# A change to a kernel

A Trainium2 kernel in Tile for eight cores. Each change is traced through the code before it is run; then its result is given, and at the end why.

## The inputs

From the reference program:

~~~python
kernel_name = 'mk_adaln_d1_jaxref_r8_ee359a'
~~~

The reference program's inputs, by name, type and shape, before any split over the cores:

~~~text
L0_attn_x: bfloat16 [4, 256, 512]
L0_attn_Wq: bfloat16 [512, 512]
L0_attn_Wk: bfloat16 [512, 128]
L0_attn_Wv: bfloat16 [512, 128]
L0_attn_Wo: bfloat16 [512, 512]
L0_ffn_w12: bfloat16 [1024, 512]
L0_ffn_b12: bfloat16 [1024]
L0_ffn_w3: bfloat16 [512, 512]
L0_ffn_b3: bfloat16 [512]
L0_c: bfloat16 [4, 512]
L0_wmod: bfloat16 [512, 3072]
~~~

## The kernel

This version passes the check below.

~~~python
import numpy as np
import ml_dtypes
import concourse.bass as bass
from concourse import mybir
from concourse.libnrt import (
    TRN2_NUM_CORES_PER_NODE,
    PhysicalAddress,
    get_dma_mask_from_physical,
    logical_to_physical_core_id,
)
A = mybir.ActivationFunctionType
O = mybir.AluOpType
BF = mybir.dt.bfloat16
F32 = mybir.dt.float32
CORES = ("core_a", "core_b", "hbm")
GROUPS = [list(range(8))]
def input_shard_spec():
    return {
        "L0_attn_x": (("core_a", "core_b"), None, None),
        "L0_ffn_w12": (CORES, None),
        "L0_ffn_w3": (CORES, None),
        "L0_wmod": (None, CORES),
    }
def _consts():
    inv = 1.0 / 10000.0 ** (np.arange(0, 16, 2) / 16.0)
    rot = np.zeros((128, 128), np.float32)
    for j in range(4):
        b = 32 * j
        for r in range(8):
            for a, c in ((r, r), (r + 24, r), (r + 8, r + 8), (r + 16, r + 8),
                         (r + 8, r + 16), (r + 16, r + 16), (r, r + 24), (r + 24, r + 24)):
                rot[b + a, b + c] = 1.0
    perm = np.zeros((2, 128, 256), np.float32)
    rest = np.zeros((2, 128, 256 + 128 + 128), np.float32)
    for h in range(2):
        order = [np.arange(64) + 64 * blk for blk in (h, 1 - h, 3 - h, 2 + h)]
        t0 = np.concatenate(order[:2])
        t1 = np.concatenate(order[2:])
        tok = np.concatenate([t0, t1])
        ang = tok[None, :] * inv[:, None]
        cos, sin = np.cos(ang), np.sin(ang)
        rest[h, :, 0:256] = np.tile(np.concatenate([cos, cos, sin, -sin], 0), (4, 1))
        for k, t in enumerate((t0, t1)):
            perm[h, t - 128 * k, 128 * k + np.arange(128)] = 1.0
            rest[h, :, 256 + 64 * k:320 + 64 * k] = t[:, None] <= t[None, :64]
        rest[h, :, 384:512] = rot
    return perm.astype(ml_dtypes.bfloat16), rest.astype(ml_dtypes.bfloat16)
def kernel(tc, ins, outs):
    E = mybir.EngineType
    with (
        tc.sbuf_pool(name="sb", bufs=1) as sb,
        tc.psum_pool(name="ps", bufs=1) as ps,
        tc.manual_schedule(engines={E.PE, E.Activation, E.DVE, E.Pool, E.SP}),
    ):
        _body(tc, ins, outs, sb, ps)
def _body(tc, ins, outs, sb, ps):
    nc = tc.nc
    E = mybir.EngineType
    pe, dve, act, pool, sp = nc.tensor, nc.vector, nc.scalar, nc.gpsimd, nc.sync
    ins = {k: v[tuple(slice(None) for _ in v.shape)] for k, v in ins.items()}
    x, out = ins["L0_attn_x"], outs[0][:, :, :]
    cperm, crest = _consts()
    cperm = nc.inline_tensor(cperm, name="adaln_perm")
    crest = nc.inline_tensor(crest, name="adaln_rest")
    def T(name, shape, dt=BF, **kw):
        return sb.tile(shape, dt, name=name, **kw)
    def S(name, dt=F32):
        return ps.tile([128, 2, 512 if dt is F32 else 1024], dt, tag="S", bufs=2, name=name)
    def OB(name, shape, dt=F32):
        return ps.tile(list(shape), dt, tag="o", bufs=2, name=name)
    def TB(name, shape, dt=F32):
        return ps.tile(list(shape), dt, tag="t", bufs=2, name=name)
    ones = T("ones", [128, 512])
    onef = T("onef", [128, 1], F32)
    eps = T("eps", [128, 1], F32)
    vz = T("vz", [128, 2, 8, 48])
    oz = T("oz", [128, 48])
    every = [T(f"every{b}", [128, 7, 512]) for b in range(1)]
    ident = T("ident", [128, 128])
    sel = T("sel", [8, 8, 128])
    c16 = T("c16", [16, 128])
    wm = T("wm", [128, 4, 384])
    xt = [T(f"x{k}", [128, 512]) for k in range(2)]
    pmt = T("pmt", [128, 256])
    cst = T("cst", [128, 512])
    wk = T("wk", [128, 4, 128])
    wv = T("wv", [128, 4, 128])
    wq = [T(f"wq{s}", [128, 4, 256]) for s in range(2)]
    wo = T("wo", [128, 4, 512])
    w12s = T("w12s", [128, 512])
    w3s = T("w3s", [64, 512])
    b12 = T("b12", [1, 1024])
    b3 = T("b3", [1, 512])
    kp = "(c p) f -> p c f"
    wmd = ins["L0_wmod"].rearrange(kp, p=128)
    wqd = ins["L0_attn_Wq"].rearrange(kp, p=128)
    sp.dma_start(out=c16[:], in_=ins["L0_c"].rearrange("b (c p) -> (b c) p", p=128))
    sp.dma_start(out=xt[0][:], in_=x[0, 0:128, :])
    sp.dma_start(out=xt[1][:], in_=x[0, 128:256, :])
    sp.dma_start(out=wm[:, 0:2], in_=wmd[:, 0:2])
    sp.dma_start(out=wm[:, 2:4], in_=wmd[:, 2:4])
    pid = sp.partition_id()
    h01 = pid % 2
    sp.dma_start(out=pmt[:], in_=cperm[bass.ds(h01, 1), :, :].rearrange("o p f -> (o p) f"))
    sp.dma_start(out=wq[0][:], in_=wqd[:, :, 0:256])
    act.preload_act_table_set("exp_and_others")
    rope = cst[:, 0:256]
    mask = [cst[:, 256:320], cst[:, 320:384]]
    rotP = cst[:, 384:512]
    perm = [pmt[:, 0:128], pmt[:, 128:256]]
    dve.memset(ones[:], 1.0)
    pool.affine_select(out=ident[:], in_=ones[:, 0:128], pattern=[[-1, 128]], compare_op=O.is_equal,
                       fill=0.0, base=0, channel_multiplier=1)
    pool.memset(eps[:], 1e-5)
    pool.memset(onef[:], 1.0)
    pool.memset(vz[:], 0.0)
    pool.memset(oz[:], 0.0)
    pool.memset(oz[:, 16:32], 1.0)
    pool.tensor_copy(sel[:], ident[0:8, 0:8].unsqueeze(2).to_broadcast([8, 8, 128]))
    pool.memset(every[0][:], 0.0)
    early = S("early")
    def warm(n, cols=512):
        for _ in range(n):
            pe.matmul(early[:, 0, 0:cols], ones[:, 0:128], ones[:, 0:cols], start=True, stop=True)
    warm(4)
    th = T("th", [16, 128], F32)
    sc16 = T("sc16", [16, 128])
    sct = T("sct", [128, 4, 4])
    act.activation(th[:], c16[:], A.Tanh, scale=0.5)
    act.preload_act_table_set("natural_log_exp_and_others")
    act.dma_start(out=wk[:], in_=ins["L0_attn_Wk"].rearrange(kp, p=128))
    dve.scalar_tensor_tensor(sc16[:], th[:], 1.0, c16[:], op0=O.add, op1=O.mult)
    warm(1, 192)
    pct = TB("pct", (128, 16), BF)
    pe.transpose(pct[:], sc16[:], ident[0:16, 0:16])
    mv = [T(f"mv{k}", [128, 2], F32) for k in range(3)]
    rs = [T(f"rs{k}", [128, 1], F32) for k in range(3)]
    hn = [T(f"hn{k}", [128, 512]) for k in range(2)]
    def stats(k, srcs):
        st = T(f"st{k}", [128, len(srcs), 6], F32)
        for i, src in enumerate(srcs):
            dve.bn_stats(st[:, i, :], src)
        dve.bn_aggr(mv[k][:], st[:].rearrange("p n s -> p (n s)"))
    def rstd(k):
        act.activation(rs[k][:], mv[k][:, 1:2], A.Ln, bias=eps[:, 0:1])
        act.activation(rs[k][:], rs[k][:], A.Exp, scale=-0.5)
    def norm_x(k):
        dve.tensor_scalar(hn[k][:], xt[k][:], mv[k][:, 0:1], rs[k][:, 0:1], op0=O.subtract, op1=O.mult)
    stats(0, [xt[0][:]])
    dve.tensor_copy(sct[:], pct[:].rearrange("p (b c) -> p c b", b=4))
    rstd(0)
    stats(1, [xt[1][:]])
    norm_x(0)
    warm(3)
    pm = TB("pm", (128, 3, 4))
    def pm_mm(k):
        for j in range(3):
            pe.matmul(pm[:, j, :], wm[:, k, 128 * j:128 * (j + 1)], sct[:, k, :], start=k == 0 and j == 0, stop=k == 3,
                      skip_group_check=True)
    pm_mm(0)
    pm_mm(1)
    pm_mm(2)
    pm_mm(3)
    warm(1)
    act.activation(rs[1][:], mv[1][:, 1:2], A.Ln, bias=eps[:, 0:1])
    wk2 = T("wk2", [128, 4, 8, 2, 16])
    wk5 = wk[:].rearrange("p c (g d) -> p c g d", g=8)
    msend = T("msend", [128, 8, 3], F32)
    for h in range(2):
        act.activation(msend[:].rearrange("p (b h) j -> p b h j", h=2)[:, :, h, :],
                       pm[:].rearrange("p j b -> p b j"), A.Copy, scale=0.5)
    act.activation(rs[1][:], rs[1][:], A.Exp, scale=-0.5)
    norm_x(1)
    dve.tensor_copy(wk2[:], wk5.unsqueeze(3).to_broadcast([128, 4, 8, 2, 16]))
    act.copy(cst[0:1, 0:1], msend[0:1, 0, 0:1])
    sp.dma_start(out=cst[:], in_=crest[bass.ds(h01, 1), :, :].rearrange("o p f -> (o p) f"))
    sp.dma_start(out=wq[1][:], in_=wqd[:, :, 256:512])
    sp.dma_start(out=wv[:], in_=ins["L0_attn_Wv"].rearrange(kp, p=128))
    sp.dma_start(out=w12s[:], in_=ins["L0_ffn_w12"])
    sp.dma_start(out=w3s[:], in_=ins["L0_ffn_w3"])
    wod = ins["L0_attn_Wo"].rearrange("(s a i d) f -> s i a d f", s=2, a=8, i=2, d=16)
    for s in range(2):
        for i in range(2):
            sp.dma_start(out=wo[:, 2 * s + i, :], in_=wod[s, i])
    sp.dma_start(out=b12[:], in_=ins["L0_ffn_b12"].unsqueeze(0))
    sp.dma_start(out=b3[:], in_=ins["L0_ffn_b3"].unsqueeze(0))
    modr = T("modr", [128, 8, 3], F32)
    with tc.collective(replica_groups=GROUPS, shared_outs=[modr[:]], sems=1) as cc:
        (recv,) = cc.sems
        inc = cc.remote_dma_broadcast_einops(modr[:], msend[:], remote_sem=recv, rearrange="R p S f -> S p R f")
        cc.wait_inc(recv, inc, acquire=[modr[:]])
    mod = modr[:].rearrange("p r j -> p (r j)")
    sa, ca, ga, sb_, cb, gb = (mod[:, 4 * i:4 * i + 4] for i in range(6))
    wq2 = T("wq2", [128, 4, 2, 4, 4, 2, 16])
    wq6 = [w[:].rearrange("p c (j i d) -> p c i j d", j=4, i=4) for w in wq]
    wkd = wk2[:].rearrange("p c (s j) a d -> p c s (j a d)", s=2)
    wqd_ = wq2[:].rearrange("p c s i j a d -> p c s i (j a d)")
    def dupq(eng, c, s):
        eng.tensor_copy(wq2[:, c, s], wq6[s][:, c].unsqueeze(3).to_broadcast([128, 4, 4, 2, 16]))
    phT = [OB("phT", (128, 2, 256), BF) for _ in range(2)]
    phf = [phT[f // 2][:, f % 2, :] for f in range(4)]
    for k in range(2):
        for f in range(4):
            pe.transpose(phf[f][:, 128 * k:128 * (k + 1)], hn[k][:, 128 * f:128 * (f + 1)], perm[k])
        warm(1, 256)
    warm(1, 256)
    ca1 = T("ca1", [128, 4], F32)
    hT = T("hT", [128, 4, 256])
    dve.tensor_scalar(ca1[:], ca, 1.0, None, op0=O.add)
    cb1 = T("cb1", [128, 4], F32)
    sg = T("sg", [128, 2, 4], F32)
    ab = T("ab", [128, 2, 4], F32)
    gc = T("gc", [128, 8])
    gT = T("gT", [8, 128])
    gbc = []
    gab = mod.rearrange("p (k f) -> p k f", f=4)[:, 2:6:3, :]
    def mod_h(eng, f):
        if eng is act:
            act.activation(hT[:, f, :], phf[f], A.Identity, scale=ca1[:, f:f + 1], bias=sa[:, f:f + 1])
        else:
            dve.tensor_scalar(hT[:, f, :], phf[f], ca1[:, f:f + 1], sa[:, f:f + 1], op0=O.mult, op1=O.add)
    def gate_rows(n, where):
        pg = where("pg", (128, 512))
        for f in range(4):
            pe.matmul(pg[:, 128 * f:128 * (f + 1)], sel[:, 4 * n + f, :], gT[:], start=True, stop=True)
        g = T(f"gbc{n}", [128, 512])
        gbc.append(g)
        return lambda: act.copy(g[:], pg[:])
    mod_h(dve, 0)
    mod_h(act, 2)
    mod_h(dve, 1)
    mod_h(act, 3)
    dve.tensor_scalar(sg[:], gab, 0.0, 0.5, op0=O.is_ge, op1=O.subtract)
    dupq(pool, 1, 0)
    dupq(dve, 0, 0)
    dve.tensor_tensor(ab[:], gab, sg[:], op=O.mult)
    dupq(dve, 2, 0)
    dve.scalar_tensor_tensor(gc[:].rearrange("p (k f) -> p k f", k=2), ab[:], 0.125, sg[:], op0=O.max, op1=O.mult)
    dupq(pool, 3, 0)
    pool.tensor_scalar(cb1[:], cb, 1.0, None, op0=O.add)
    kcs = T("kcs", [128, 2, 256])
    krT = T("krT", [128, 2, 256])
    qT = [T(f"qT{s}", [128, 4, 128]) for s in range(2)]
    qown = hT[:].rearrange("p c (k t) -> p c k t", k=2)[:, :, :, 0:64]
    rq = rope.rearrange("p (k t) -> p k t", k=2)[:, :, 0:64].unsqueeze(1).to_broadcast([128, 2, 2, 64])
    pk = [None, None]
    pq = [[None, None], [None, None]]
    forder = (0, 2, 1, 3)
    zorder = (0, 1, 2, 3)
    def k_mm(s):
        pk[s] = OB("pk", (128, 256))
        for n, c in enumerate(forder):
            pe.matmul(pk[s][:], wkd[:, c, s], hT[:, c, :], start=n == 0, stop=n == 3)
    def k_rope(s):
        dve.tensor_tensor(kcs[:, s, :], pk[s][:], rope, op=O.mult)
    def k_rot(s):
        pr = OB("pr", (128, 256))
        pe.matmul(pr[:], rotP, kcs[:, s, :], start=True, stop=True)
        if s:
            dve.tensor_copy(krT[:, s, :], pr[:])
        else:
            act.copy(krT[:, s, :], pr[:])
    def q_mm(s, b, ap):
        for i in range(2):
            for n, c in enumerate(forder):
                pe.matmul(ap[:, 128 * i:128 * i + 128].rearrange("p (k t) -> p k t", k=2), wqd_[:, c, s, 2 * b + i],
                          qown[:, c], start=n == 0, stop=n == 3)
        pq[s][b] = ap
    def q_rope(s, b):
        dve.tensor_tensor(qT[s][:, 2 * b:2 * b + 2, :].rearrange("p i (k t) -> p i k t", k=2),
                          pq[s][b].rearrange("p (i k t) -> p i k t", i=2, k=2), rq, op=O.mult)
    k_mm(0)
    k_rope(0)
    pqa = S("pqa")
    q_mm(0, 0, pqa[:, 0, 0:256])
    pgt = TB("pgt", (8, 128), BF)
    pe.transpose(pgt[:], gc[:], ident[:])
    dve.tensor_scalar(gT[:], pgt[:], 4.0, None, op0=O.mult)
    q_rope(0, 0)
    k_rot(0)
    q_mm(0, 1, early[:, 1, 0:256])
    q_rope(0, 1)
    gate_rows(0, TB)()
    k_mm(1)
    k_rope(1)
    et = {}
    oT = T("oT", [128, 2, 256])
    oL = [None, None]
    lnl = T("lnl", [128, 2, 256], F32)
    def scores0(u):
        s, j0 = divmod(2 * u, 4)
        t0 = S("t0")
        for d in range(2):
            j = j0 + d
            r = slice(32 * j, 32 * j + 32)
            pe.matmul(t0[:, d, :], krT[r, s, 0:128], qT[s][r], start=True, stop=True, tile_position=(32 * j, 0))
        e0 = T("e0", [128, 8, 128], bufs=4)
        act.activation(e0[:].rearrange("p (d i) t -> p d (i t)", d=2), t0[:], A.Exp, scale=0.25)
        et[u] = [e0]
    def scores1(u):
        s, j0 = divmod(2 * u, 4)
        t1 = [TB("t1", (128, 256)) for _ in range(2)]
        for d in range(2):
            j = j0 + d
            r = slice(32 * j, 32 * j + 32)
            pe.matmul(t1[d][:], krT[r, s, 128:256], qT[s][r, :, 64:128], start=True, stop=True,
                      tile_position=(32 * j, 0))
        e1 = T("e1", [128, 8, 64], bufs=4)
        for d in range(2):
            act.activation(e1[:, 4 * d:4 * d + 4, :].rearrange("p i t -> p (i t)"), t1[d][:], A.Exp, scale=0.25)
        et[u].append(e1)
    def mask0(u):
        e0 = et[u][0]
        dve.tensor_tensor(e0[:, :, 0:64], e0[:, :, 0:64], mask[0].unsqueeze(1).to_broadcast([128, 8, 64]), op=O.mult)
    def mask1(u):
        e1 = et[u][1]
        dve.tensor_tensor(e1[:], e1[:], mask[1].unsqueeze(1).to_broadcast([128, 8, 64]), op=O.mult)
    def pvs(u):
        e0, e1 = et[u]
        s, j0 = divmod(2 * u, 4)
        if oL[s] is None:
            oL[s] = OB("oL", (128, 2, 256))
        for kt in range(2):
            for hh in range(2):
                z = slice(16 - 16 * hh, 48 - 16 * hh)
                for w in range(2):
                    for d in range(2):
                        j = j0 + d
                        o = oL[s][32 * j:32 * j + 32, w, :].rearrange("p (i q) -> p i q", i=2)
                        i0 = 4 * d + 2 * hh
                        rhs = e1[:, i0:i0 + 2, :] if kt else e0[:, i0:i0 + 2, :]
                        lhsT = oz[:, z] if w else vz[:, kt, 4 * s + j, z]
                        pe.matmul(o[:, :, 64:128] if kt else o, lhsT, rhs, start=kt == 0 and hh == 0 and w == 0,
                                  stop=kt == 1 and hh == 1, tile_position=(0, 32 * j), skip_group_check=True)
    def norm(s):
        rl = T("rl", [128, 256], F32, bufs=2)
        act.activation(lnl[:, s, :], oL[s][:, 1, :], A.Ln)
        for i in range(2):
            c = slice(128 * i, 128 * i + 128)
            act.activation(rl[:, c], lnl[:, s, c], A.Exp, scale=-1.0)
            dve.tensor_tensor(oT[:, s, c], oL[s][:, 0, c], rl[:, c], op=O.mult)
    wog = T("wog", [128, 4, 512])
    w3g = T("w3g", [128, 4, 512])
    b3g = T("b3g", [1, 512])
    for c in range(2):
        dupq(pool, c, 1)
    scores0(0)
    dupq(dve, 2, 1)
    dupq(dve, 3, 1)
    scores1(0)
    scores0(1)
    k_rot(1)
    pv = OB("pv", (128, 2, 128))
    for k in range(2):
        for c in range(4):
            pe.matmul(pv[:, k, :], hT[:, c, 128 * k:128 * (k + 1)], wv[:, c, :], start=c == 0, stop=c == 3)
    dve.tensor_copy(vz[:, :, :, 16:32], pv[:].rearrange("p k (g d) -> p k g d", g=8))
    pq1 = [OB("pq1", (128, 256)) for _ in range(2)]
    q_mm(1, 0, pq1[0][:])
    q_mm(1, 1, pq1[1][:])
    gate_mm = gate_rows(1, OB)
    mask0(0)
    q_rope(1, 0)
    q_rope(1, 1)
    scores1(1)
    gate_mm()
    pw = OB("pw", (128, 768), BF)
    for c in range(4):
        pe.transpose(pw[:, 128 * c:128 * (c + 1)], w12s[:, 128 * c:128 * (c + 1)], ident[:])
    for c in range(4):
        pe.transpose(pw[:, 512 + 64 * c:512 + 64 * (c + 1)], w3s[:, 128 * c:128 * (c + 1)], ident[0:64, 0:64])
    for c in range(2):
        pool.tensor_tensor(wog[:, c, :], wo[:, c, :], gbc[0][:], op=O.mult)
    wsend = T("wsend", [128, 768])
    mask1(0)
    scores0(2)
    dve.tensor_copy(wsend[:], pw[:])
    scores1(2)
    mask0(1)
    pvs(0)
    mask1(1)
    scores0(3)
    wall = T("wall", [128, 8, 768])
    with tc.collective(replica_groups=GROUPS, shared_outs=[wall[:]], sems=1) as cc:
        (recv,) = cc.sems
        inc = cc.remote_dma_broadcast_einops(wall[:], wsend[:], remote_sem=recv, repeat="R p f -> S p R f")
        cc.wait_inc(recv, inc, acquire=[wall[:]])
    w12T = wall[:, :, 0:512].rearrange("p r (c m) -> p r c m", c=4)
    w3T = wall[:, :, 512:768].rearrange("p r (c n) -> p r c n", c=4)
    for c in range(2, 4):
        pool.tensor_tensor(wog[:, c, :], wo[:, c, :], gbc[0][:], op=O.mult)
    def w3_gate(eng, c):
        eng.tensor_tensor(w3g[:, c, :].rearrange("p (r n) -> p r n", r=8), w3T[:, :, c, :],
                          gbc[1][:].rearrange("p (r n) -> p r n", r=8), op=O.mult)
    w3_gate(pool, 0)
    w3_gate(pool, 1)
    pvs(1)
    mask0(2)
    scores1(3)
    mask1(2)
    px = [TB("px", (128, 256)) for _ in range(2)]
    def x_mm(px):
        for b in range(2):
            pe.matmul(px[b][0:64, :], perm[0][:, 0:64], xt[0][:, 256 * b:256 * (b + 1)], start=True, stop=False,
                      skip_group_check=True)
            pe.matmul(px[b][64:128, :], perm[1][:, 0:64], xt[1][:, 256 * b:256 * (b + 1)], start=True, stop=False,
                      skip_group_check=True)
    def wo_mm(px, c, stop=False, bs=(0, 1)):
        for b in bs:
            pe.matmul(px[b][:], oT[:, c // 2, 128 * (c % 2):128 * (c % 2) + 128], wog[:, c, 256 * b:256 * (b + 1)],
                      start=False, stop=stop, skip_group_check=True)
    okc = T("okc", [128, 2], F32)
    bad = T("bad", [1, 1], mybir.dt.int32)
    sq = T("sq", [128, 2, 256], F32)
    pc = []
    def check(s):
        dve.tensor_tensor(sq[:, s, :], lnl[:, s, :], lnl[:, s, :], op=O.mult)
        dve.tensor_scalar(sq[:, s, :], sq[:, s, :], 3600.0, 0.0, op0=O.is_le, op1=O.add, accum_out=okc[:, s:s + 1])
    def check_sum():
        pc.append(OB("pc", (1, 1)))
        for s in range(2):
            pe.matmul(pc[0][:], okc[:, s:s + 1], onef[:], start=s == 0, stop=s == 1)
    def check_flag():
        dve.tensor_scalar(bad[:], pc[0][:], 65536.0, None, op0=O.not_equal)
        return nc.values_load(bad[0:1, 0:1], engines=[E.PE, E.Activation, E.DVE], min_val=0, max_val=1)
    pvs(2)
    mask0(3)
    mask1(3)
    norm(0)
    x_mm(px)
    pvs(3)
    wo_mm(px, 0)
    wo_mm(px, 1)
    check(0)
    norm(1)
    wo_mm(px, 2, bs=(0,))
    wo_mm(px, 3, True, bs=(0,))
    wo_mm(px, 2, bs=(1,))
    wo_mm(px, 3, True, bs=(1,))
    def safe_attention():
        pmx = TB("pmx", (128, 128), BF)
        nm = T("nm", [128, 256], F32)
        pe.transpose(pmx[:], cst[:, 256:384], ident[:])
        dve.memset(nm[0:64, 128:256], -1e30)
        dve.memset(nm[64:128, 0:128], 0.0)
        dve.tensor_scalar(nm[0:64, 0:128], pmx[0:64, :], 1.0, 1e30, op0=O.subtract, op1=O.mult)
        dve.tensor_scalar(nm[64:128, 128:256], pmx[64:128, :], 1.0, 1e30, op0=O.subtract, op1=O.mult)
        on = T("on", [128, 2, 2, 4, 2, 16])
        for h in range(32):
            s, j, hh, ii = h // 16, h // 4 % 4, h // 2 % 2, h % 2
            r = slice(32 * j, 32 * j + 32)
            p = S("psafe")
            pe.matmul(p[:, 0, 0:256], qT[s][r, h % 4, :], krT[r, s, :], start=True, stop=True,
                      tile_position=(32 * j, 0))
            sm = T("sm", [128, 256], F32, bufs=2)
            mx = T("mx", [128, 1], F32, bufs=2)
            ls = T("ls", [128, 1], F32, bufs=2)
            es = T("es", [128, 256], bufs=2)
            eT = T("eT", [128, 2, 128], bufs=2)
            dve.tensor_tensor(sm[:], p[:, 0, 0:256], nm[:], op=O.add)
            dve.reduce_max(mx[:], sm[:], axis=mybir.AxisListType.X)
            dve.tensor_scalar(mx[:], mx[:], -0.25, None, op0=O.mult)
            act.activation(es[:], sm[:], A.Exp, scale=0.25, bias=mx[:, 0:1], accum_out=ls[:])
            pT = TB("pT", (128, 2, 128), BF)
            for kt in range(2):
                pe.transpose(pT[:, kt, :], es[:, 128 * kt:128 * kt + 128], ident[:])
            dve.tensor_copy(eT[:], pT[:])
            po = OB("po", (128, 16))
            for kt in range(2):
                pe.matmul(po[:], eT[:, kt, :], vz[:, kt, 4 * s + j, 16:32], start=kt == 0, stop=kt == 1)
            dve.reciprocal(ls[:], ls[:])
            dve.tensor_scalar(on[:, s, ii, j, hh, :], po[:], ls[:, 0:1], None, op0=O.mult)
        for s in range(2):
            for ii in range(2):
                pT = TB("pT", (128, 2, 128), BF)
                pe.transpose(pT[:, 0, :], on[:, s, ii].rearrange("p j h d -> p (j h d)"), ident[:])
                dve.tensor_copy(oT[:, s, 128 * ii:128 * ii + 128], pT[:, 0, :])
    res = T("res", [128, 512])
    def rest(px, guarded):
        pz = [S("pz") for _ in range(2)]
        def warm2(n, cols=512):
            for _ in range(n):
                pe.matmul(pz[0][:, 0, 0:cols], ones[:, 0:128], ones[:, 0:cols], start=True, stop=True)
        warm2(3)
        flag = None
        if guarded:
            check(1)
            check_sum()
        warm2(2)
        h2 = T("h2", [128, 512])
        stats(2, [px[b][:] for b in range(2)])
        nm2 = T("nm2", [128, 1], F32)
        act.activation(rs[2][:], mv[2][:, 1:2], A.Ln, bias=eps[:, 0:1])
        act.activation(rs[2][:], rs[2][:], A.Exp, scale=-0.5)
        h2T = T("h2T", [128, 4, 128])
        if guarded:
            flag = check_flag()
        dve.scalar_tensor_tensor(nm2[:], mv[2][:, 0:1], -1.0, rs[2][:], op0=O.mult, op1=O.mult)
        dve.tensor_scalar(h2[:, 0:256], px[0][:], mv[2][:, 0:1], rs[2][:, 0:1], op0=O.subtract, op1=O.mult)
        act.activation(h2[:, 256:512], px[1][:], A.Identity, scale=rs[2][:, 0:1], bias=nm2[:, 0:1])
        act.preload_act_table(A.Silu)
        ph2 = [OB("ph2", (128, 2, 128), BF) for _ in range(2)]
        pf2 = [ph2[f // 2][:, f % 2, :] for f in range(4)]
        def zreg(r):
            return pz[(r % 4) // 2][:, r // 4, 128 * (r % 2):128 * (r % 2) + 128]
        def z_mm(r, c, stop):
            pe.matmul(zreg(r), w12T[:, r, c, :], h2T[:, c, :], start=False, stop=stop, skip_group_check=True)
        for r in range(8):
            pe.matmul(zreg(r), b12[0:1, 128 * r:128 * (r + 1)], ones[0:1, 0:128], start=r % 2 == 0, stop=False,
                      skip_group_check=True)
        for f in range(4):
            pe.transpose(pf2[f], h2[:, 128 * f:128 * (f + 1)], ident[:])
        for f in zorder:
            if f == 9:
                act.activation(h2T[:, f, :], pf2[f], A.Identity, scale=cb1[:, f:f + 1], bias=sb_[:, f:f + 1])
            else:
                dve.tensor_scalar(h2T[:, f, :], pf2[f], cb1[:, f:f + 1], sb_[:, f:f + 1], op0=O.mult, op1=O.add)
        if guarded:
            w3_gate(dve, 2)
            w3_gate(dve, 3)
            dve.tensor_tensor(b3g[:], b3[:], gbc[1][0:1, :], op=O.mult)
        x4T = T("x4T", [128, 4, 128])
        rorder = (0, 1, 4, 5, 2, 3, 6, 7)
        for c in zorder[:2]:
            for r in rorder:
                z_mm(r, c, False)
        for a in range(2):
            for r in rorder[4 * a:4 * a + 4]:
                for c in zorder[2:]:
                    z_mm(r, c, c == 3)
            sil = T("sil", [128, 256], F32, bufs=2)
            act.activation(sil[:], pz[a][:, 0, 0:256], A.Silu)
            dve.tensor_tensor(x4T[:, 2 * a:2 * a + 2, :].rearrange("p u q -> p (u q)"), pz[a][:, 1, 0:256], sil[:],
                              op=O.mult)
        for b in range(2):
            pe.matmul(px[b][:], ones[0:1, 0:128], b3g[:, 256 * b:256 * b + 256], start=False, stop=False,
                      skip_group_check=True)
        for a in range(2):
            for b in range(2):
                for c in (2 * a, 2 * a + 1):
                    pe.matmul(px[b][:], x4T[:, c, :], w3g[:, c, 256 * b:256 * b + 256], start=False, stop=c == 3,
                              skip_group_check=True)
        act.copy(res[:, 0:256], px[0][:])
        dve.tensor_copy(res[:, 256:512], px[1][:])
        return flag
    flag = rest(px, True)
    with tc.If(flag > 0):
        safe_attention()
        px = [TB("px", (128, 256)) for _ in range(2)]
        x_mm(px)
        for c in range(4):
            wo_mm(px, c, c == 3)
        rest(px, False)
    full = slice(0, 512)
    pieces = [(n, full if n else slice(256 * b, 256 * b + 256), slice(32 * n, 32 * n + 32))
              for n in range(4) for b in range(1 if n else 2)]
    with tc.collective(replica_groups=GROUPS, shared_outs=[e[:] for e in every], sems=4) as cc:
        recv = cc.sems
        for arm in tc.SwitchCoreId([E.Pool], n=2 * TRN2_NUM_CORES_PER_NODE):
            rank = arm.logical % 8
            root = logical_to_physical_core_id(arm.logical - rank, arm.node_id_4, trn_type="TRN2")
            if rank:
                pa = PhysicalAddress.from_phys(root)
                mask_e = get_dma_mask_from_physical(arm.pa.phys, root)
                for n, c, p in pieces:
                    cc.remote_dma(every[0][p, rank - 1, c], res[p, c], remote_sem=recv[n], pid=pa.pnc,
                                  routing_id=pa.rid, dma_engine_mask=mask_e)
            else:
                cc.wait_entry_barrier(synchronizes=[])
                total = 0
                for r in range(1, 8):
                    src = logical_to_physical_core_id(arm.logical + r, arm.node_id_4, trn_type="TRN2")
                    total += bin(get_dma_mask_from_physical(src, root)).count("1")
                for n in range(4):
                    cc.wait_inc(recv[n], total if n else 2 * total, acquire=[every[0][32 * n:32 * n + 32]])
    act.dma_start(out=out[0, 0:64, :], in_=res[0:64, :])
    act.dma_start(out=out[0, 192:256, :], in_=res[64:128, :])
    for n in range(4):
        p = slice(32 * n, 32 * n + 32)
        r0 = 64 + 32 * n
        r1 = 32 * n + (128 if n > 1 else 0)
        sp.dma_start(out=out[:, r0:r0 + 32, :].rearrange("b p f -> p b f"), in_=every[0][p, 0:7:2, :])
        act.dma_start(out=out[1:4, r1:r1 + 32, :].rearrange("b p f -> p b f"), in_=every[0][p, 1:7:2, :])
~~~

## The check

Each version is built for the chip and then run in the instruction-level simulator with its race detector on. The run must end, and the outputs must be finite and agree with the reference within bounds. A version can fail by a data race, a semaphore race, a deadlock, NaN or inf, wrong values, a read of memory that it has not written, or a refusal by the build. The simulator fills memory that was never written with NaN and refuses most reads of bytes that still belong to an earlier tile. Tile gives a tile its slot at its first write; tiles of one tag take their slots in the order in which the code first writes them, while other ready work may be reordered; a deadlock over slots is found when the kernel is built.

## Change 1, to the kernel above

~~~diff
--- before.py
+++ after.py
@@ -225,7 +225,7 @@
             pe.matmul(pg[:, 128 * f:128 * (f + 1)], sel[:, 4 * n + f, :], gT[:], start=True, stop=True)
         g = T(f"gbc{n}", [128, 512])
         gbc.append(g)
-        return lambda: act.copy(g[:], pg[:])
+        return lambda eng: (eng.copy if eng is act else eng.tensor_copy)(g[:], pg[:])
     mod_h(dve, 0)
     mod_h(act, 2)
     mod_h(dve, 1)
@@ -280,9 +280,7 @@
     k_rot(0)
     q_mm(0, 1, early[:, 1, 0:256])
     q_rope(0, 1)
-    gate_rows(0, TB)()
-    k_mm(1)
-    k_rope(1)
+    gate_rows(0, TB)(act)
     et = {}
     oT = T("oT", [128, 2, 256])
     oL = [None, None]
@@ -309,29 +307,26 @@
         for d in range(2):
             act.activation(e1[:, 4 * d:4 * d + 4, :].rearrange("p i t -> p (i t)"), t1[d][:], A.Exp, scale=0.25)
         et[u].append(e1)
-    def mask0(u):
+    def mask0(u, eng=dve):
         e0 = et[u][0]
-        dve.tensor_tensor(e0[:, :, 0:64], e0[:, :, 0:64], mask[0].unsqueeze(1).to_broadcast([128, 8, 64]), op=O.mult)
+        eng.tensor_tensor(e0[:, :, 0:64], e0[:, :, 0:64], mask[0].unsqueeze(1).to_broadcast([128, 8, 64]), op=O.mult)
     def mask1(u):
         e1 = et[u][1]
         dve.tensor_tensor(e1[:], e1[:], mask[1].unsqueeze(1).to_broadcast([128, 8, 64]), op=O.mult)
-    def pvs(u):
-        e0, e1 = et[u]
-        s, j0 = divmod(2 * u, 4)
-        if oL[s] is None:
-            oL[s] = OB("oL", (128, 2, 256))
+    def pvs(s):
+        oL[s] = OB("oL", (128, 2, 256))
         for kt in range(2):
             for hh in range(2):
                 z = slice(16 - 16 * hh, 48 - 16 * hh)
                 for w in range(2):
-                    for d in range(2):
-                        j = j0 + d
+                    for j in range(4):
+                        ek = et[2 * s + j // 2][kt]
                         o = oL[s][32 * j:32 * j + 32, w, :].rearrange("p (i q) -> p i q", i=2)
-                        i0 = 4 * d + 2 * hh
-                        rhs = e1[:, i0:i0 + 2, :] if kt else e0[:, i0:i0 + 2, :]
+                        i0 = 4 * (j % 2) + 2 * hh
                         lhsT = oz[:, z] if w else vz[:, kt, 4 * s + j, z]
-                        pe.matmul(o[:, :, 64:128] if kt else o, lhsT, rhs, start=kt == 0 and hh == 0 and w == 0,
-                                  stop=kt == 1 and hh == 1, tile_position=(0, 32 * j), skip_group_check=True)
+                        pe.matmul(o[:, :, 64:128] if kt else o, lhsT, ek[:, i0:i0 + 2, :],
+                                  start=kt == 0 and hh == 0 and w == 0, stop=kt == 1 and hh == 1,
+                                  tile_position=(0, 32 * j), skip_group_check=True)
     def norm(s):
         rl = T("rl", [128, 256], F32, bufs=2)
         act.activation(lnl[:, s, :], oL[s][:, 1, :], A.Ln)
@@ -342,44 +337,41 @@
     wog = T("wog", [128, 4, 512])
     w3g = T("w3g", [128, 4, 512])
     b3g = T("b3g", [1, 512])
-    for c in range(2):
+    for c in range(4):
         dupq(pool, c, 1)
     scores0(0)
-    dupq(dve, 2, 1)
-    dupq(dve, 3, 1)
     scores1(0)
+    k_mm(1)
+    k_rope(1)
     scores0(1)
-    k_rot(1)
     pv = OB("pv", (128, 2, 128))
     for k in range(2):
         for c in range(4):
             pe.matmul(pv[:, k, :], hT[:, c, 128 * k:128 * (k + 1)], wv[:, c, :], start=c == 0, stop=c == 3)
     dve.tensor_copy(vz[:, :, :, 16:32], pv[:].rearrange("p k (g d) -> p k g d", g=8))
+    k_rot(1)
     pq1 = [OB("pq1", (128, 256)) for _ in range(2)]
     q_mm(1, 0, pq1[0][:])
-    q_mm(1, 1, pq1[1][:])
-    gate_mm = gate_rows(1, OB)
     mask0(0)
     q_rope(1, 0)
+    scores1(1)
+    q_mm(1, 1, pq1[1][:])
     q_rope(1, 1)
-    scores1(1)
-    gate_mm()
+    gate_copy = gate_rows(1, OB)
     pw = OB("pw", (128, 768), BF)
     for c in range(4):
         pe.transpose(pw[:, 128 * c:128 * (c + 1)], w12s[:, 128 * c:128 * (c + 1)], ident[:])
     for c in range(4):
         pe.transpose(pw[:, 512 + 64 * c:512 + 64 * (c + 1)], w3s[:, 128 * c:128 * (c + 1)], ident[0:64, 0:64])
-    for c in range(2):
-        pool.tensor_tensor(wog[:, c, :], wo[:, c, :], gbc[0][:], op=O.mult)
-    wsend = T("wsend", [128, 768])
+    pool.tensor_tensor(wog[:, 0, :], wo[:, 0, :], gbc[0][:], op=O.mult)
+    gate_copy(pool)
+    mask0(1, pool)
     mask1(0)
     scores0(2)
+    wsend = T("wsend", [128, 768])
     dve.tensor_copy(wsend[:], pw[:])
     scores1(2)
-    mask0(1)
-    pvs(0)
     mask1(1)
-    scores0(3)
     wall = T("wall", [128, 8, 768])
     with tc.collective(replica_groups=GROUPS, shared_outs=[wall[:]], sems=1) as cc:
         (recv,) = cc.sems
@@ -387,16 +379,15 @@
         cc.wait_inc(recv, inc, acquire=[wall[:]])
     w12T = wall[:, :, 0:512].rearrange("p r (c m) -> p r c m", c=4)
     w3T = wall[:, :, 512:768].rearrange("p r (c n) -> p r c n", c=4)
-    for c in range(2, 4):
+    for c in range(1, 4):
         pool.tensor_tensor(wog[:, c, :], wo[:, c, :], gbc[0][:], op=O.mult)
-    def w3_gate(eng, c):
-        eng.tensor_tensor(w3g[:, c, :].rearrange("p (r n) -> p r n", r=8), w3T[:, :, c, :],
-                          gbc[1][:].rearrange("p (r n) -> p r n", r=8), op=O.mult)
-    w3_gate(pool, 0)
-    w3_gate(pool, 1)
-    pvs(1)
+    for c in range(4):
+        pool.tensor_tensor(w3g[:, c, :].rearrange("p (r n) -> p r n", r=8), w3T[:, :, c, :],
+                           gbc[1][:].rearrange("p (r n) -> p r n", r=8), op=O.mult)
+    scores0(3)
+    pvs(0)
+    scores1(3)
     mask0(2)
-    scores1(3)
     mask1(2)
     px = [TB("px", (128, 256)) for _ in range(2)]
     def x_mm(px):
@@ -423,20 +414,19 @@
     def check_flag():
         dve.tensor_scalar(bad[:], pc[0][:], 65536.0, None, op0=O.not_equal)
         return nc.values_load(bad[0:1, 0:1], engines=[E.PE, E.Activation, E.DVE], min_val=0, max_val=1)
-    pvs(2)
     mask0(3)
     mask1(3)
     norm(0)
     x_mm(px)
-    pvs(3)
     wo_mm(px, 0)
     wo_mm(px, 1)
+    pvs(1)
     check(0)
     norm(1)
-    wo_mm(px, 2, bs=(0,))
-    wo_mm(px, 3, True, bs=(0,))
-    wo_mm(px, 2, bs=(1,))
-    wo_mm(px, 3, True, bs=(1,))
+    check(1)
+    for b in range(2):
+        wo_mm(px, 2, bs=(b,))
+        wo_mm(px, 3, True, bs=(b,))
     def safe_attention():
         pmx = TB("pmx", (128, 128), BF)
         nm = T("nm", [128, 256], F32)
@@ -477,14 +467,15 @@
                 dve.tensor_copy(oT[:, s, 128 * ii:128 * ii + 128], pT[:, 0, :])
     res = T("res", [128, 512])
     def rest(px, guarded):
-        pz = [S("pz") for _ in range(2)]
+        pz0 = S("pz")
+        pz = [pz0[:, 0, 0:256], S("pz")[:, 0, 0:256]]
         def warm2(n, cols=512):
             for _ in range(n):
-                pe.matmul(pz[0][:, 0, 0:cols], ones[:, 0:128], ones[:, 0:cols], start=True, stop=True)
+                pe.matmul(pz0[:, 0, 0:cols], ones[:, 0:128], ones[:, 0:cols], start=True, stop=True)
         warm2(3)
         flag = None
         if guarded:
-            check(1)
+            dve.tensor_tensor(b3g[:], b3[:], gbc[1][0:1, :], op=O.mult)
             check_sum()
         warm2(2)
         h2 = T("h2", [128, 512])
@@ -501,13 +492,18 @@
         act.preload_act_table(A.Silu)
         ph2 = [OB("ph2", (128, 2, 128), BF) for _ in range(2)]
         pf2 = [ph2[f // 2][:, f % 2, :] for f in range(4)]
-        def zreg(r):
-            return pz[(r % 4) // 2][:, r // 4, 128 * (r % 2):128 * (r % 2) + 128]
-        def z_mm(r, c, stop):
-            pe.matmul(zreg(r), w12T[:, r, c, :], h2T[:, c, :], start=False, stop=stop, skip_group_check=True)
-        for r in range(8):
-            pe.matmul(zreg(r), b12[0:1, 128 * r:128 * (r + 1)], ones[0:1, 0:128], start=r % 2 == 0, stop=False,
-                      skip_group_check=True)
+        def z_bias(u):
+            for i in range(2):
+                r = u + 4 * i
+                pe.matmul(pz[u][:, 128 * i:128 * i + 128], b12[0:1, 128 * r:128 * (r + 1)], ones[0:1, 0:128],
+                          start=i == 0, stop=False, skip_group_check=True)
+        def z_mm(u, cs):
+            for i in range(2):
+                for c in cs:
+                    pe.matmul(pz[u][:, 128 * i:128 * i + 128], w12T[:, u + 4 * i, c, :], h2T[:, c, :], start=False,
+                              stop=c == 3, skip_group_check=True)
+        z_bias(0)
+        z_bias(1)
         for f in range(4):
             pe.transpose(pf2[f], h2[:, 128 * f:128 * (f + 1)], ident[:])
         for f in zorder:
@@ -515,33 +511,33 @@
                 act.activation(h2T[:, f, :], pf2[f], A.Identity, scale=cb1[:, f:f + 1], bias=sb_[:, f:f + 1])
             else:
                 dve.tensor_scalar(h2T[:, f, :], pf2[f], cb1[:, f:f + 1], sb_[:, f:f + 1], op0=O.mult, op1=O.add)
-        if guarded:
-            w3_gate(dve, 2)
-            w3_gate(dve, 3)
-            dve.tensor_tensor(b3g[:], b3[:], gbc[1][0:1, :], op=O.mult)
         x4T = T("x4T", [128, 4, 128])
-        rorder = (0, 1, 4, 5, 2, 3, 6, 7)
-        for c in zorder[:2]:
-            for r in rorder:
-                z_mm(r, c, False)
-        for a in range(2):
-            for r in rorder[4 * a:4 * a + 4]:
-                for c in zorder[2:]:
-                    z_mm(r, c, c == 3)
-            sil = T("sil", [128, 256], F32, bufs=2)
-            act.activation(sil[:], pz[a][:, 0, 0:256], A.Silu)
-            dve.tensor_tensor(x4T[:, 2 * a:2 * a + 2, :].rearrange("p u q -> p (u q)"), pz[a][:, 1, 0:256], sil[:],
-                              op=O.mult)
+        def x4(u):
+            sil = T("sil", [128, 128], F32, bufs=2)
+            act.activation(sil[:], pz[u][:, 0:128], A.Silu)
+            dve.tensor_tensor(x4T[:, u, :], pz[u][:, 128:256], sil[:], op=O.mult)
+        def w3_mm(u):
+            for b in range(2):
+                pe.matmul(px[b][:], x4T[:, u, :], w3g[:, u, 256 * b:256 * b + 256], start=False, stop=u == 3,
+                          skip_group_check=True)
+        z_mm(0, (0, 1))
+        z_mm(1, (0, 1))
+        z_mm(0, (2, 3))
+        x4(0)
+        z_mm(1, (2, 3))
+        x4(1)
+        for u in (2, 3):
+            pz.append(OB("pz", (128, 256)))
+            z_bias(u)
+            z_mm(u, range(4))
+            x4(u)
         for b in range(2):
             pe.matmul(px[b][:], ones[0:1, 0:128], b3g[:, 256 * b:256 * b + 256], start=False, stop=False,
                       skip_group_check=True)
-        for a in range(2):
-            for b in range(2):
-                for c in (2 * a, 2 * a + 1):
-                    pe.matmul(px[b][:], x4T[:, c, :], w3g[:, c, 256 * b:256 * b + 256], start=False, stop=c == 3,
-                              skip_group_check=True)
-        act.copy(res[:, 0:256], px[0][:])
-        dve.tensor_copy(res[:, 256:512], px[1][:])
+        for u in range(4):
+            w3_mm(u)
+        dve.tensor_copy(res[:, 0:256], px[0][:])
+        act.copy(res[:, 256:512], px[1][:])
         return flag
     flag = rest(px, True)
     with tc.If(flag > 0):
~~~

### Trace

**Step 1. Hunks in the diff's order.**
- `gate_rows` now returns `lambda eng: ...(g[:], pg[:])`. It touches SBUF tile `gbc{n}` and PSUM tile `pg` (512 fp32, one bank, tag `t` or `o`).
- The first gate is called with `(act)`. `k_mm(1)` and `k_rope(1)` move to after `scores1(0)`.
- `mask0` takes an engine. `pvs` takes `s` and runs all four `j` for a half in one call (tag `o`, tile `oL`).
- All four `dupq(.., c, 1)` go to Pool. `k_rot(1)`, `q_mm(1, 1)` and `scores1(1)` are reordered. `gate_copy = gate_rows(1, OB)` is followed later by `gate_copy(pool)`. `mask0(1, pool)` is new.
- After the broadcast, Pool does `wog` 1 to 3 and `w3g` 0 to 3. `scores0(3)`, `pvs(0)` and `scores1(3)` are reordered.
- `pvs(1)` follows `wo_mm(px, 1)`, and `check(1)` moves ahead of the last output products.
- In `rest`, `pz` becomes four regions of 256 columns, two from tag `S` and two from tag `o`. Bias, product, SiLU and W3 loops are regrouped by `u`. `b3g` is computed earlier, and the engines of the two `res` copies swap.

**Step 2. The `gate_rows` lambda and its two callers.**
The first call is `gate_rows(0, TB)(act)`. With `eng is act` it resolves to `act.copy(g[:], pg[:])`. ScalarE may read PSUM, so `gbc0` is written as before.

The second call is `gate_copy = gate_rows(1, OB)`, then `gate_copy(pool)`. `eng is act` is false, so the expression is `pool.tensor_copy(g[:], pg[:])`. Here `pool` is `nc.gpsimd`, from the line `pe, dve, act, pool, sp = nc.tensor, nc.vector, nc.scalar, nc.gpsimd, nc.sync`.

Which memory is `pg` in? `pg = where("pg", (128, 512))` with `where` equal to `OB`, and `OB` returns `ps.tile(list(shape), dt, tag="o", bufs=2, name=name)`. `ps` is `tc.psum_pool(name="ps", bufs=1)`, so the source is a PSUM bank. Nothing between copies it to SBUF first.

The Trainium skill's PSUM page says GpSimd has no PSUM read or write port, and that a GpSimd op with a PSUM operand fails the back end's verifier. The engine is named explicitly rather than through `nc.any`, and all five engines are under `manual_schedule`, so no printed line moves the copy to another engine. The operand is illegal for its engine on every schedule.

**Step 3. Does any other new Pool instruction touch PSUM?**
`mask0(1, pool)` works on `et[1][0]`, an SBUF `e0` tile, and on `mask[0]`, a slice of `cst`. `dupq(pool, c, 1)` reads `wq[1]` and writes `wq2`, both SBUF. `wog` reads `wo` and `gbc[0]`; `w3g` reads `wall` and `gbc[1]`. All of these are in SBUF, so the gate copy stands alone.

**Step 4. Could a slot cycle in tag `o` come first?**
The order of first writes is phT, phT, pk0, pr0, pk1, pv, pr1, pq1[0], pq1[1], pg, pw, oL0, oL1, pc, ph2, ph2, pz2, pz3.

If the two slots pass on in turn, each tile waits for the tile two places earlier.
- pk1 waits for pk0, read by `k_rope(0)`.
- pv waits for pr0, copied by ScalarE in `k_rot(0)`.
- pr1 waits for pk1, read by `k_rope(1)`, which DVE issues before the copy into `vz`.
- pq1[0] waits for pv, and that copy precedes DVE's copy of pr1.
- pq1[1] waits for pr1, whose copy precedes `mask0(0)`.
- pg waits for pq1[0], read by `q_rope(1, 0)`.
- pw waits for pq1[1], read by `q_rope(1, 1)`.
- oL0 waits for pg, freed by the Pool copy. Pool reaches that copy after four `dupq` and one `wog`, none of which needs oL0.
- oL1 waits for pw, freed by the copy into `wsend`.
- pc waits for oL0, whose last reader is in `norm(0)`.
- The ph2 pair waits for oL1 and pc, read in `norm(1)` and `check_flag`.
- pz2 and pz3 wait for the ph2 tiles, read by the `h2T` loop, which DVE issues before any `x4`.

No cycle appears.

**Step 5. Tags `S` and `t`.**
For `S` the order is early, pqa, four `t0`, then two `pz`. `t0(0)` needs early or pqa done, and their last readers are `q_rope(0, 1)` and `q_rope(0, 0)`, both before `scores0(0)`. Each later `t0` needs an Exp two places back, already queued on ScalarE.

For `t`, px takes the slots of the last `t1` pair, freed by the Exps of `scores1(3)`, and `x_mm` is issued after them. Nothing blocks.

**Step 6. The regrouped `pvs`.**
For `s=0`, `j=0..3`, `ek = et[j // 2][kt]` and `i0 = 4 * (j % 2) + 2 * hh`. That gives j=0: et[0], rows 0 or 2; j=1: et[0], rows 4 or 6; j=3: et[1], rows 4 or 6. These match the old `d` arithmetic.

`start` holds for `kt == 0`, `hh == 0`, `w == 0`, once per quadrant j; with w=1 the bits are clear and the write overwrites. `pvs(0)` needs e1 of u=0 and 1, and both `mask1` calls precede it.

For `s=1`, `mask0(3)` and `mask1(3)` are issued before `pvs(1)`. Values hold.

**Step 7. The new z regions.**
`z_bias(u)` writes columns 0 to 127 with start, then 128 to 255 without start in the same bank, where the cleared bits make it overwrite.

`z_mm(0, (0, 1))` adds chunks 0 and 1 to r=0 and r=4; `z_mm(0, (2, 3))` finishes both. At u=3, r=3 and r=7 get all four chunks. `x4(u)` takes the SiLU of r=u and multiplies by r=u+4, the same pairing as the old `zreg`.

`warm2` writes `pz0` before `z_bias(0)` restarts that bank. No value is lost.

**Step 8. `b3g` and `check(1)`.**
`b3g` reads `gbc[1]`, written only by the Pool copy of step 2. `check(1)` reads `lnl[:, 1, :]`, written by `norm(1)` just above it. Both have writers ahead of them in the text.

**Step 9. Weighing.**
One certain fault is left: `pool.tensor_copy` with a PSUM source, met while the kernel is built and independent of schedule. The slot orders, accumulation groups and new reads show no earlier failure. The forecast is that the build refuses the kernel at the `gbc1` copy on GpSimd.

Verdict before the run: the build refuses it (chance of passing: 2 in 100).

### Result

The version was refused by the build.

~~~text
ValueError: I-385 (InstTensorCopy): ins[0], tensor 'pg_369', is in PSUM, which the Pool engine (nc.gpsimd) cannot read or write, and the compiler refuses it. Issue this instruction on nc.vector or nc.scalar, or give it a tensor in SBUF
~~~

## Trying a fix

Step 2 found this fault: tensor 'pg_369', ins[0] of the InstTensorCopy I-385, is the PSUM tile pg that gate_copy(pool) reads. The copy into gbc1 needs an engine with PSUM access; ScalarE took it before the change. The other new Pool instructions use SBUF.

~~~diff
--- before.py
+++ after.py
@@ -365,5 +365,5 @@
         pe.transpose(pw[:, 512 + 64 * c:512 + 64 * (c + 1)], w3s[:, 128 * c:128 * (c + 1)], ident[0:64, 0:64])
     pool.tensor_tensor(wog[:, 0, :], wo[:, 0, :], gbc[0][:], op=O.mult)
-    gate_copy(pool)
+    gate_copy(act)
     mask0(1, pool)
     mask1(0)
~~~

The copy becomes act.copy from pg into gbc1, legal for PSUM. It stands behind the Exps of scores1(1) and ahead of the Exp of scores0(2) on ScalarE, and waits only for four gate matmuls whose inputs are ready, so oL0 still gets its slot. Pool later reads gbc1 across engines, which Tile orders. The main risk is a second fault that the build refusal hid in the many reordered lines; none was found. Chance of passing: 88 in 100.

The patched version passed the check.

The run confirms that ScalarE may take the copy out of `pg` and that no second fault stood behind the refusal; the patched version was not run on a chip. The patch cures the fault for the check. It gives up the copy on Pool, which returns to ScalarE; `gate_copy(dve)` at the same place is another legal engine. "waits only for four gate matmuls" omits that `pg` first needs the slot that `q_rope(1, 0)` frees.

## Why change 1 failed

The deciding rule, that GpSimd can neither read nor write PSUM, is stated by the message and by the Trainium skill's PSUM page. Schedule and values play no part. The kernel before the change had `return lambda: act.copy(g[:], pg[:])`, so the engine was fixed to ScalarE, which may read PSUM, and no caller could choose another.

On a chip. The build refuses this version, so no program exists and nothing reaches a chip.

The trace in hindsight. Step 2 decided it: it followed `gate_copy(pool)` through the lambda to `pool.tensor_copy` and `pg` back to the PSUM pool.

One count is short. Step 4 says Pool reaches the copy "after four `dupq` and one `wog`"; Pool has six `dupq` ahead of it, since `dupq(pool, 1, 0)` and `dupq(pool, 3, 0)` come earlier. None of them needs `oL0`, so the conclusion stands.

Step 5 is wrong about one slot: it says each later `t0` needs an Exp two places back, but the second `t0` takes the slot of `early`, whose last reader is `q_rope(0, 1)` on DVE. That read is issued before `scores0(0)`, so nothing blocks there either.

Steps 4 and 5 leave out the tiles written under `tc.If`, such as `psafe` and `po`, so their slot lists are incomplete for that arm.

The refusal itself settles nothing about slots, masks or z regions. The patched version, with the masks, the z regions and the order of first writes unchanged, passed the check; of the slots, only the release of `pg` moved, from Pool to ScalarE. The trace named no second fault, and none appeared.

To carry over. When a change makes the engine of an instruction a parameter, follow every caller's argument to the instruction built and check that engine against the memory of each operand, source and destination: GpSimd can neither read nor write PSUM.
